# A change to a kernel

A Trainium2 kernel in raw Bass. Each change is traced through the code before it is run; then its result is given, and at the end why.

## The inputs

The reference program's inputs, by name, type and shape:

~~~text
x: float32 [6250, 512]
src: int32 [100000]
dst: int32 [100000]
L0_gnn_W_self1: float32 [512, 512]
L0_gnn_W_neigh1: float32 [512, 512]
L0_gnn_b1: float32 [512]
L0_gnn_W_self2: float32 [512, 512]
L0_gnn_W_neigh2: float32 [512, 512]
L0_gnn_b2: float32 [512]
L0_ffn_Wg: float32 [512, 8]
L0_ffn_W1: float32 [8, 512, 512]
L0_ffn_b1: float32 [8, 512]
L0_ffn_W2: float32 [8, 512, 512]
L0_ffn_b2: float32 [8, 512]
L0_ffn_gamma: float32 [8, 512]
L0_ffn_beta: float32 [8, 512]
~~~

## The kernel

This version passes the check below. Parts that the changes do not touch are left out, as marked.

~~~python
from contextlib import ExitStack
import numpy as np
import concourse.bass as bass
from concourse import mybir
F32 = mybir.dt.float32
F32R = mybir.dt.float32r
I32 = mybir.dt.int32
U32 = mybir.dt.uint32
ALU = mybir.AluOpType
ACT = mybir.ActivationFunctionType
AX = mybir.AxisListType
P = 128
N, D, E = 6250, 512, 100000
NE = 8
KC = D // P
NT = -(-N // P)
LAST = N - P
EPS = 1e-5
G = 9
# ... lines 20 to 24 left out
IDX_AT = {0: 5, 5: 4}
SELW = 3
# ... lines 27 to 35 stand in the diff
def build(nc, x, src, dst, w_self1, w_neigh1, b1, w_self2, w_neigh2, b2, Wg, W1, eb1, W2, eb2, gamma, beta, out):
    xn_d = nc.dram_tensor("xn_scratch", (N, D), F32, kind="Internal").ap()
    h1_d = nc.dram_tensor("h1_scratch", (N, D), F32, kind="Internal").ap()
    x2_d = nc.dram_tensor("x2_scratch", (N, D), F32, kind="Internal").ap()
    disp_d = nc.dram_tensor("dispatch_scratch", (NE * REGION, D), F32, kind="Internal").ap()
    y_d = nc.dram_tensor("expert_out_scratch", (YT * P, D), F32, kind="Internal").ap()
    with ExitStack() as ctx:
        def sem(name):
            return ctx.enter_context(nc.semaphore(name))
        def sbc(c, name, shape, dt=F32):
            return c.enter_context(nc.sbuf_tensor(name, shape, dt))
        def sb(name, shape, dt=F32):
            return sbc(ctx, name, shape, dt)
# ... lines 49 to 51 left out
        iota = sb("iota", [P, P])
# ... lines 53 to 59 left out
        one2 = sb("one2", [2, P], F32R)
        ones_col = sb("ones_col", [P, 2], F32R)
        eps_col = sb("eps_col", [P, 1])
        rsel = sb("rsel", [2, 2])
        rseli = sb("rseli", [2, 2], I32)
# ... lines 65 to 78 stand in the diff
        posi = sb("posi", [P, NT, 2], I32)
        gate = sb("gate", [P, 2, NT])
# ... lines 81 to 113 left out
        with ExitStack() as c2:
# ... lines 115 to 121 left out
            aT = sbc(c2, "aT", [P, 2, KC, P], F32R)
            sT = sbc(c2, "sT", [P, 2, KC, P], F32R)
# ... lines 124 to 127 left out
            xT = sbc(c2, "xT", [P, KC, P])
            deg_m = sbc(c2, "deg_m", [P, 1])
            bst = sbc(c2, "bst", [P, 6])
            mv = sbc(c2, "mv", [P, 2])
            std = sbc(c2, "std", [P, 1])
            rstd = sbc(c2, "rstd", [P, 1])
            nmr = sbc(c2, "nmr", [P, 1])
            lg = sbc(c2, "lg", [P, NE])
            mx8 = sbc(c2, "mx8", [P, NE])
            ix8 = sbc(c2, "ix8", [P, NE], U32)
            e01 = sbc(c2, "e01", [P, 2])
# ... lines 139 to 143 left out
            nrow = sbc(c2, "nrow", [P, NE])
            ti_i = sbc(c2, "ti_i", [P, NE, NT], I32)
# ... lines 146 to 156 stand in the diff
        with ExitStack() as c3:
            m_x = sbc(c3, "m_x", [P, D])
            m_xT = sbc(c3, "m_xT", [P, 2, KC, P], F32R)
            m_h = sbc(c3, "m_h", [P, D])
            m_hT = sbc(c3, "m_hT", [P, 2, KC, P], F32R)
            m_n = sbc(c3, "m_n", [P, D])
            m_ng = sbc(c3, "m_ng", [P, D])
            m_y = sbc(c3, "m_y", [P, D])
            m_bst = sbc(c3, "m_bst", [P, 6])
            m_mv = sbc(c3, "m_mv", [P, 2])
# ... lines 167 to 174 stand in the diff
            c_t = sbc(c4, "c_t", [P, CB, D])
            c_idx = sbc(c4, "c_idx", [P, CB, 2], I32)
        ps = ctx.enter_context(nc.psum_tensor("ps", [P, 8, 512], F32))
        agg_p, deg_p, aT_p, sT_p, dense_p, xT_p, lg_p, pre_p = (ps[:, i, :] for i in range(8))
        mxT_p, mh_p, mhT_p, my_p = (ps[:, i, :] for i in range(4))
# ... lines 180 to 190 left out
        s_edges = sem("s_edges")
        s_tab = sem("s_tab")
# ... lines 193 to 198 stand in the diff
        s_whi = sem("s_whi")
        s_wlo = sem("s_wlo")
        s_passed = sem("s_passed")
        s_bset = sem("s_bset")
        s_const2 = sem("s_const2")
        s_cv2 = sem("s_cv2")
        s_gate = sem("s_gate")
# ... lines 206 to 212 stand in the diff
               "posi scat").split()} for l in range(2)]
        L_rows = [[sem(f"s{l + 1}_rows{k}") for k in range(G)] for l in range(2)]
        s_cnt = sem("s_cnt")
        s_gexp = sem("s_gexp")
        s_zero = sem("s_zero")
        M = {n: sem(f"m_{n}") for n in ("x xT xHi xLo h relu hT hHi hLo y bst mv std r b norm gam out "
# ... lines 219 to 223 left out
        s_cacc = sem("s_cacc")
        s_cout = sem("s_cout")
# ... lines 226 to 235 stand in the diff
                act.activation(wts[par][:, m, 0], w_raw[:, m], ACT.Copy).then_inc(s_whi, 1)
        def weights_lo(dve, n, par):
            for m in range(2):
                dve.wait_ge(s_whi, n * 2 + m + 1)
                dve.tensor_tensor(wts[par][:, m, 1], w_raw[:, m], wts[par][:, m, 0].bitcast(F32),
                                  ALU.subtract).then_inc(s_wlo, 1)
        def alone(eng, semaphore, v):
            eng.wait_ge(semaphore, v)
# ... lines 244 to 256 stand in the diff
                group(g, c0 + 1, t0 + G, {k - G: f for k, f in steps.items() if k >= G})
                with eng.If_lt(eng.to_reg(c0 + 2), eng.to_reg(c1)):
                    with eng.Fori(c0 + 2, c1) as c:
# ... lines 260 to 273 stand in the diff
        def rows_at(t, n):
            return t[start_of(n):start_of(n) + P, :] if isinstance(n, int) else t[bass.ds(n * P, P), :]
        @block.sync
        def _(sp):
# ... lines 278 to 288 left out
            def load_set(n, wa, wb, ba, bb):
                if not (isinstance(n, int) and n == 0):
                    sp.wait_ge(s_wset, n)
# ... lines 292 to 299 stand in the diff
            tail_rows = (E - full) // P
            for j, lst in enumerate((src, dst)):
# ... lines 302 to 319 left out
            for l, own, res_d, res in ((0, xn_d, h1_d, h_t), (1, h1_d, x2_d, x2_t)):
# ... lines 321 to 338 left out
                def store_tile(n):
# ... lines 340 to 342 left out
                    sp.dma_start(rows_at(res_d, n), res[:]).then_inc(S["store"], 16)
# ... lines 344 to 346 left out
                    store_tile(n)
                load_tile(NT - 1)
# ... lines 349 to 391 stand in the diff
                    if not (isinstance(a, int) and a == 0):
                        alone(sp, s_ct, n - CB + 1)
# ... lines 394 to 411 left out
        def _(pool):
# ... lines 413 to 431 left out
            did(pool.affine_select(out=ident[:], in_=ident[:], compare_op=ALU.not_equal, fill=1.0, base=0,
                                   pattern=[[-1, P]], channel_multiplier=1))
            did(pool.memset(upper[:], 1.0), wait=True)
            did(pool.affine_select(out=upper[:], in_=upper[:], compare_op=ALU.is_ge, fill=0.0, base=-1,
                                   pattern=[[1, P]], channel_multiplier=-1))
            did(pool.memset(srcT[:, ET:ETP], 0))
            did(pool.memset(dstT[:, ET:ETP], FAR))
# ... lines 439 to 449 stand in the diff
                        pool.tensor_copy(wts[par][:, m, 0], w_raw[:, m]).then_inc(s_split, 1)
                        alone(pool, s_split, base + 5 * m + 1)
                        pool.tensor_tensor(wts[par][:, m, 1], w_raw[:, m], wts[par][:, m, 0].bitcast(F32),
                                           ALU.subtract).then_inc(s_split, 1)
                    pool.tensor_copy(bias[par][:, m, :], bias_raw[:, m, :]).then_inc(s_split, 1)
                    alone(pool, s_split, base + 5 * m + 3)
                    pool.tensor_scalar(bias_t[:], bias[par][:, m, :].bitcast(F32), rsel[:, 1:2], None,
                                       ALU.mult).then_inc(s_split, 1)
                    pool.tensor_scalar(bias_u[:], bias_raw[:, m, :], rsel[:, 0:1], None,
                                       ALU.mult).then_inc(s_split, 1)
                    alone(pool, s_split, base + 5 * m + 5)
                    pool.tensor_tensor(bias[par][:, m, :], bias_t[:], bias_u[:], ALU.add) \
                        .then_inc(s_wset if m else s_bset, 1)
                    if not m:
                        alone(pool, s_bset, n + 1)
# ... lines 465 to 468 left out
            for l, rows_d in ((0, xn_d), (1, h1_d)):
                S = L[l]
                if l == 0:
                    pool.wait_ge(s_xn, 16 * LN_CH)
                else:
# ... lines 474 to 479 stand in the diff
                        if k in IDX_AT:
                            w = IDX_AT[k]
                            alone(pool, S["hi"], c * G + (k + w))
                            alone(pool, S["lo"], c * G + (k + w))
                            pool.tensor_copy(idx[:, k:k + w], srcT[:, bass.ds(t + k, w)]).then_inc(S["idx"], 1)
                            alone(pool, S["idx"], c * len(IDX_AT) + (1 + (k > 0)))
                        pool.indirect_dma_start(
                            rows[:, k, :], None, rows_d,
                            bass.IndirectOffsetOnAxis(ap=idx[:, k:k + 1], axis=0)).then_inc(L_rows[l][k], 16)
                    run_hooks(hooks, G)
                def scatter(n):
                    alone(pool, S["posi"], n + 1)
                    for j in range(2):
                        pool.indirect_dma_start(
# ... lines 494 to 522 stand in the diff
                    if not (isinstance(a, int) and a == 0):
                        alone(pool, s_cacc, n - CB + 1)
                        alone(pool, s_cy[j], 32 * a)
                    pool.tensor_copy(c_idx[:, j, :], posi[:, n, :] if isinstance(n, int) else
                                     posi[:, bass.ds(n, 1), :].rearrange("p a j -> p (a j)")).then_inc(s_cidx, 1)
# ... lines 528 to 536 left out
        def _(act):
# ... lines 538 to 542 left out
            def ln_norm(c):
# ... lines 544 to 546 left out
                for j in range(LN_ROWS):
                    i = act.activation(ln_out[c % 3][:, j, :], ln_in[c % 3][:, j, :], ACT.Identity,
                                       bias=ln_b[c % 2][:, j:j + 1], scale=ln_r[c % 2][:, j:j + 1])
# ... lines 550 to 558 left out
            for l in range(2):
# ... lines 560 to 564 left out
                def halves(g, c, t, hooks):
# ... lines 566 to 571 left out
                def evac(g):
# ... lines 573 to 576 left out
                    act.activation(agg_s[:], agg_p, ACT.Identity,
                                   scale=rdeg[:, g:g + 1] if isinstance(g, int) else
# ... lines 579 to 588 stand in the diff
                    act.wait_ge(S["store"], n * 16)
                    act.activation(h_t[:], dense_p, ACT.Relu).then_inc(S["res"], 1)
                def sqrt2(n):
                    act.wait_ge(S["mv"], n + 1)
                    act.activation(std[:], mv[:, 1:2], ACT.Sqrt, bias=eps_col[:, 0:1],
                                   scale=1.0).then_inc(S["std"], 1)
                def norm2(n):
                    act.wait_ge(S["nmr"], n + 1)
                    act.wait_ge(S["scat"], n * 32)
                    act.wait_ge(S["xT"], n)
                    act.activation(xn2_t[:], x2_t[:], ACT.Identity, bias=nmr[:, 0:1],
                                   scale=rstd[:, 0:1]).then_inc(S["xn2"], 1)
                def xT_copy(n):
# ... lines 602 to 620 stand in the diff
                act.wait_ge(M["hT"], q)
                act.activation(m_h[:], mh_p, ACT.Relu).then_inc(M["relu"], 1)
            def m_norm(q):
                act.wait_ge(M["mv"], q + 1)
                act.activation(m_std[:], m_mv[:, 1:2], ACT.Sqrt, bias=eps_col[:, 0:1],
                               scale=1.0).then_inc(M["std"], 1)
                act.wait_ge(M["b"], q + 1)
# ... lines 628 to 652 stand in the diff
        def _(dve):
            kv = [0]
# ... lines 655 to 741 left out
            dve.wait_ge(s_tab, TAB_DONE)
            for l in range(2):
# ... lines 744 to 756 stand in the diff
                def tile_iota(g, c0):
                    dve.wait_ge(S["lo"], c0 * G + G)
                    dve.tensor_scalar(iota_g[:], iota[:], start_col[:, bass.ds(g, 1)], None,
                                      ALU.add).then_inc(S["iota"], 1)
                    dve.wait_ge(S["iota"], g + 1)
                def select(g, c, t, hooks):
# ... lines 763 to 775 left out
                def degree(g):
# ... lines 777 to 811 left out
                    dve.tensor_copy(lg[:], lg_p[:, 0:NE]).then_inc(S["lg"], 1)
# ... lines 813 to 818 left out
                    dve.tensor_copy(e01[:], ix8[:, 0:2]).then_inc(S["e01"], 1)
# ... lines 820 to 824 left out
                    dve.tensor_tensor(mask_s[:], mask[:, 0, :], mask[:, 1, :], ALU.add).then_inc(S["msum"], 1)
                def places(n):
# ... lines 827 to 830 left out
                    dve.tensor_tensor(prod[:], mask[:], place[:].unsqueeze(1).to_broadcast([P, 2, NE]),
                                      ALU.mult).then_inc(S["prod"], 1)
                    dve.wait_ge(S["prod"], n + 1)
                    pf = posf[:, n, :] if isinstance(n, int) else posf[:, bass.ds(n, 1), :].rearrange("p a j -> p (a j)")
                    dve.tensor_reduce(out=pf, in_=prod[:], axis=AX.X, op=ALU.add).then_inc(S["pos"], 1)
# ... lines 836 to 845 stand in the diff
                ins.then_inc(s_cnt, 1)
                dve.wait_ge(s_cnt, kc[0])
            dve.wait_ge(L[1]["posi"], NT)
            dve.wait_ge(L[1]["run"], NT)
            cstep(dve.tensor_tensor(gate_d[:], top2[:, 1, :], top2[:, 0, :], ALU.subtract))
            cstep(dve.tensor_copy(tab_rows[:], run[0:1, :]))
# ... lines 852 to 866 stand in the diff
                    lambda: dve.tensor_tensor(
                        pos_c[:], pos_c[:], shift[:, 0:NE - 1].unsqueeze(1).to_broadcast([P, 2 * NT, NE - 1]),
# ... lines 869 to 874 left out
            def x_lo(q):
                dve.wait_ge(M["xHi"], q + 1)
                dve.tensor_tensor(m_xT[:, 1].rearrange("p k n -> p (k n)"), mxT_p,
                                  m_xT[:, 0].rearrange("p k n -> p (k n)").bitcast(F32),
                                  ALU.subtract).then_inc(M["xLo"], 1)
            def h_lo(q):
                dve.wait_ge(M["hHi"], q + 1)
# ... lines 882 to 917 stand in the diff
            dve.reciprocal(gate[:, 0, :], gate_d[:]).then_inc(s_gate, 1)
            dve.wait_ge(s_gate, 2)
            dve.tensor_tensor(gate[:, 1, :], gate_e[:], gate[:, 0, :], ALU.mult).then_inc(s_gate, 1)
# ... lines 921 to 938 left out
        def _(pe):
# ... lines 940 to 948 left out
            pe.wait_ge(s_tab, 17)
# ... lines 950 to 960 stand in the diff
                S = L[l]
                pe.sem_inc(S["seg"], G)
                def opening(g, c0):
                    pe.wait_ge(S["evac"], g)
# ... lines 965 to 967 left out
                def sums(g, c, t, hooks):
# ... lines 969 to 975 left out
                    run_hooks(hooks, G)
                def closing(g):
# ... lines 978 to 1003 stand in the diff
                    for k in range(KC):
                        i = pe.transpose(xT_p[:, k * P:(k + 1) * P], xn2_t[:, k * P:(k + 1) * P], ident[:])
                    i.then_inc(S["xT"], 1)
                def logits(n):
                    pe.wait_ge(S["xTc"], n + 1)
# ... lines 1009 to 1012 left out
                    i.then_inc(S["logit"], 1)
                def prefix(n):
                    pe.wait_ge(S["msum"], n + 1)
# ... lines 1016 to 1024 stand in the diff
                pe.wait_ge(M["xLo"], q)
# ... lines 1026 to 1065 stand in the diff
    import concourse.bacc as bacc
    from concourse.bass_utils import run_bass_kernel_spmd
    nc = bacc.Bacc("TRN2", target_bir_lowering=False, num_devices=1)
    arrays, args = {}, []
    for name in _INS:
        a = np.ascontiguousarray(inputs[name])
        arrays[f"in_{name}"] = a
        args.append(nc.dram_tensor(f"in_{name}", a.shape, mybir.dt.from_np(a.dtype), kind="ExternalInput").ap())
    args.append(nc.dram_tensor("out_0", (N, D), F32, kind="ExternalOutput").ap())
# ... lines 1075 to 1077 left out
~~~

## The check

Each version is built for the chip and then run in the instruction-level simulator with its race detector on. The run must end, and the outputs must be finite and agree with the reference within bounds. A version can fail by a data race, a semaphore race, a deadlock, NaN or inf, wrong values, a read of memory that it has not written, or a refusal by the build. The simulator fills memory that was never written with NaN and refuses most reads of bytes that still belong to an earlier tile.

## Change 1, to the kernel above

~~~diff
--- before.py
+++ after.py
@@ -27,9 +27,9 @@
 LN_ROWS = 4
 LN_CH = -(-N // (P * LN_ROWS))
 WSPLIT_AT = (6, 10)
-MIN_TILES = 3
-REGION = NT * P + MIN_TILES * P
-YT = 2 * NT + NE * MIN_TILES + 1
+REGION = (NT + 1) * P
+YT = 2 * NT + NE + 1
+TQ = YT + 1
 CB = 7
 def start_of(g):
     return min(g * P, LAST)
@@ -65,14 +65,19 @@
         tab_first = sb("tab_first", [1, NT], I32)
         tab_group = sb("tab_group", [1, NT + 1], I32)
         tab_tiles = sb("tab_tiles", [1, NE + 1], I32)
-        tab_last = sb("tab_last", [1, NE], I32)
+        tab_end = sb("tab_end", [1, 2], I32)
+        tab_row = sb("tab_row", [1, TQ], I32)
+        tab_par = sb("tab_par", [1, TQ], I32)
+        tab_set = sb("tab_set", [1, TQ], I32)
         tab_rows = sb("tab_rows", [1, NE], I32)
-        wts = [sb(f"wts{i}", [P, 2, 2, KC, D], F32R) for i in range(2)]
+        wts_all = sb("wts", [P, 4, 2, KC, D], F32R)
+        wts = [wts_all[:, 2 * i:2 * i + 2] for i in range(2)]
         w_raw = sb("w_raw", [P, 2, KC, D])
         bias_raw = sb("bias_raw", [2, 2, D])
         bias_t = sb("bias_t", [2, D])
         bias_u = sb("bias_u", [2, D])
-        bias = [sb(f"bias{i}", [2, 2, D], F32R) for i in range(2)]
+        bias_all = sb("bias", [2, 4, D], F32R)
+        bias = [bias_all[:, 2 * i:2 * i + 2] for i in range(2)]
         wg_s = sb("wg_s", [P, KC, NE])
         top2 = sb("top2", [P, 2, NT])
         posf = sb("posf", [P, NT, 2])
@@ -146,11 +151,18 @@
             ti = sbc(c2, "ti", [P, NE, NT])
             ti_c = sbc(c2, "ti_c", [P, NE, NT])
             ntile = sbc(c2, "ntile", [P, NE])
-            ntile2 = sbc(c2, "ntile2", [P, NE])
             shift = sbc(c2, "shift", [P, NE])
             pos_c = sbc(c2, "pos_c", [P, 2 * NT, NE - 1])
             pos_s = sbc(c2, "pos_s", [P, 2 * NT])
             tcum = sbc(c2, "tcum", [1, NE + 1])
+            tq_i = sbc(c2, "tq_i", [1, TQ], I32)
+            tq = sbc(c2, "tq", [1, TQ])
+            t_cmp, t_val = (rows[0:1, i:i + 2, :].rearrange("p a d -> p (a d)")[:, 0:TQ * NE]
+                            .rearrange("p (q e) -> p q e", e=NE) for i in (0, 2))
+            t_e = sbc(c2, "t_e", [1, TQ])
+            t_in = sbc(c2, "t_in", [1, TQ])
+            t_row = sbc(c2, "t_row", [1, TQ])
+            sign = sbc(c2, "sign", [1, NE])
             ebase_i = sbc(c2, "ebase_i", [P, NE], I32)
             ebase = sbc(c2, "ebase", [P, NE])
             zrow = sbc(c2, "zrow", [P, D])
@@ -167,8 +179,8 @@
             m_std = sbc(c3, "m_std", [P, 1])
             m_r = sbc(c3, "m_r", [P, 1])
             m_b = sbc(c3, "m_b", [P, 1])
-            gam = [sbc(c3, f"gam{i}", [P, D]) for i in range(2)]
-            bet = [sbc(c3, f"bet{i}", [P, D]) for i in range(2)]
+            gam = sbc(c3, "gam", [P, 2, D])
+            bet = sbc(c3, "bet", [P, 2, D])
         with ExitStack() as c4:
             c_y = sbc(c4, "c_y", [P, CB, 2, D])
             c_x = sbc(c4, "c_x", [P, CB, D])
@@ -193,6 +205,8 @@
         s_tabT = sem("s_tabT")
         s_raw = sem("s_raw")
         s_brow = sem("s_brow")
+        s_raw_p = sem("s_raw_p")
+        s_brow_p = sem("s_brow_p")
         s_split = sem("s_split")
         s_wset = sem("s_wset")
         s_wg = sem("s_wg")
@@ -206,7 +220,7 @@
         s_place = sem("s_place")
         s_yzero = sem("s_yzero")
         names = ("iota idx hi lo seg node rdeg0 rdeg evac aggT aggHi aggLo self selfT selfHi "
-                 "selfLo dense res store xt bst mv std rstd nmr xn2 xT xTc logit lg mx ix e01 m0 m1 msum pref "
+                 "selfLo selfUsed dense res store xt bst mv std rstd nmr xn2 xT xTc logit lg mx ix e01 m0 m1 msum pref "
                  "place run prod pos posi scat").split()
         L = [{n: sem(f"s{l + 1}_{n}") for n in names if l == 1 or n not in
               ("xt bst mv std rstd nmr xn2 xT xTc logit lg mx ix e01 m0 m1 msum pref place run prod pos "
@@ -226,10 +240,14 @@
         s_out = sem("s_out")
         CONST, CONSTV = 17, 11
         TAB_DONE = 23
-        CNT_DONE = 17
+        CNT_DONE = 28
         block = ctx.enter_context(nc.Block())
         def value(eng, cell, top):
             return eng.value_load(cell, min_val=0, max_val=top)
+        def all_tiles(eng):
+            return eng.value_load(tab_tiles[0:1, NE:NE + 1], min_val=2 * NT, max_val=YT - 1)
+        def last_but_one(eng):
+            return eng.value_load(tab_end[0:1, 0:1], min_val=2 * NT - 2, max_val=YT - 3)
         def weights_hi(act, n, par):
             act.wait_ge(s_raw, n * 32 + 32)
             for m in range(2):
@@ -244,13 +262,14 @@
             eng.sem_inc(s_passed, 1)
         def within(v, top):
             return v if isinstance(v, int) else v.with_bounds(min_val=0, max_val=top)
-        def layer(eng, group, hooks, opening=None, tail=None, lag=1):
-            def tile(g, prev):
+        def layer(eng, group, hooks, opening=None, tail=None):
+            back = max([d for fs in hooks.values() for _, d in fs] + [0])
+            def tile(g):
                 at = (lambda t, i: t[0:1, i:i + 1]) if isinstance(g, int) else (lambda t, i: t[0:1, bass.ds(i, 1)])
                 c0 = value(eng, at(tab_group, g), NT * MAXG)
                 c1 = value(eng, at(tab_group, g + 1), NT * MAXG)
                 t0 = value(eng, at(tab_first, g), ET)
-                steps = {k: [(f, prev) for f in fs] for k, fs in hooks.items()} if prev is not None else {}
+                steps = {k: [(f, g - d) for f, d in fs if not isinstance(g, int) or g >= d] for k, fs in hooks.items()}
                 if opening:
                     opening(g, c0)
                 group(g, c0, t0, {k: f for k, f in steps.items() if k < G})
@@ -260,14 +279,15 @@
                         group(g, c, within(t0 + (c - c0) * G, ETP - G), {})
                 if tail:
                     tail(g)
-            for g in range(lag):
-                tile(g, None)
-            with eng.Fori(lag, NT) as g:
-                tile(g, g - lag)
-            for n in range(NT - lag, NT):
+            for g in range(back + 1):
+                tile(g)
+            with eng.Fori(back + 1, NT) as g:
+                tile(g)
+            for g in range(NT, NT + back):
                 for k in sorted(hooks):
-                    for f in hooks[k]:
-                        f(n)
+                    for f, d in hooks[k]:
+                        if g - d < NT:
+                            f(g - d)
         def run_hooks(hooks, k):
             for f, n in hooks.get(k, []):
                 f(n)
@@ -292,8 +312,7 @@
                 sp.dma_start(w_raw[:, 0], wa.rearrange("(k p) n -> p k n", p=P)).then_inc(s_raw, 16)
                 sp.dma_start(w_raw[:, 1], wb.rearrange("(k p) n -> p k n", p=P)).then_inc(s_raw, 16)
                 for j, b in enumerate((ba, bb)):
-                    for q in range(2):
-                        sp.dma_start(bias_raw[q:q + 1, j, :], b).then_inc(s_brow, 16)
+                    sp.dma_start(bias_raw[:, j, :], b.to_broadcast([2, D])).then_inc(s_brow, 16)
             load_chunk(0)
             sp.wait_ge(s_pad, 2)
             full = (EB - 1) * EP * P
@@ -349,43 +368,34 @@
                 sp.wait_ge(S["res"], NT - 1)
                 sp.dma_start(res_d[(NT - 2) * P:(NT - 1) * P, :], res[:]).then_inc(S["store"], 16)
                 store_tile(NT - 1)
-            def expert_set(n, e, par):
-                at = (lambda t: t[e:e + 1]) if isinstance(e, int) else (lambda t: t[bass.ds(e, 1)])
-                if not (isinstance(n, int) and n == 2):
-                    load_set(n, at(W1).rearrange("a k n -> (a k) n"), at(W2).rearrange("a k n -> (a k) n"),
-                             at(eb1), at(eb2))
-                for t, d in ((gam[par], gamma), (bet[par], beta)):
-                    sp.dma_start(t[:], at(d).to_broadcast([P, D])).then_inc(M["aff"], 16)
             sp.wait_ge(L[1]["scat"], 32 * NT)
             sp.wait_ge(s_cnt, CNT_DONE)
             for e in range(NE):
                 r = value(sp, tab_rows[0:1, e:e + 1], (NE - 1) * REGION + NT * P)
-                for j in range(MIN_TILES):
-                    sp.dma_start(disp_d[bass.ds(r + j * P, P), :], zrow[:]).then_inc(s_zero, 16)
-            expert_set(2, 0, 0)
-            sp.wait_ge(s_zero, 16 * MIN_TILES * NE)
-            sp.wait_ge(s_place, 5)
-            def load_x(q, row):
+                sp.dma_start(disp_d[bass.ds(r, P), :], zrow[:]).then_inc(s_zero, 16)
+            sp.wait_ge(s_zero, 16 * NE)
+            def load_x(q):
+                row = value(sp, tab_row[0:1, q:q + 1] if isinstance(q, int) else tab_row[0:1, bass.ds(q, 1)],
+                            NE * REGION - P)
                 if not (isinstance(q, int) and q == 0):
                     sp.wait_ge(M["xT"], q)
                 sp.dma_start(m_x[:], disp_d[bass.ds(row, P), :]).then_inc(M["x"], 16)
-            with sp.Fori(0, NE // 2) as e2:
-                for par in range(2):
-                    e = e2 * 2 + par
-                    q0 = value(sp, tab_tiles[0:1, bass.ds(e, 1)], YT - 1)
-                    q1 = value(sp, tab_tiles[0:1, bass.ds(e + 1, 1)], YT - 1)
-                    load_x(q0, e * REGION)
-                    load_x(q0 + 1, e * REGION + P)
-                    nxt = within(e + 1 - ((e + 1) // NE), NE - 1)
-                    alone(sp, M["out"], q0)
-                    expert_set(e + 3, nxt, 1 - par)
-                    with sp.Fori(q0 + 2, q1) as q:
-                        load_x(q, within(e * REGION + (q - q0) * P, NE * REGION - P))
-            qT = value(sp, tab_tiles[0:1, NE:NE + 1], YT - 1)
-            load_x(qT, 0)
+            def store_y(q):
+                alone(sp, M["out"], q + 1)
+                sp.dma_start(y_d[q * P:(q + 1) * P, :] if isinstance(q, int) else y_d[bass.ds(q * P, P), :],
+                             m_y[:]).then_inc(M["store"], 16)
+            qT = all_tiles(sp)
+            load_x(0)
+            load_x(1)
+            load_x(2)
+            with sp.Fori(2, qT) as q:
+                load_x(q + 1)
+                store_y(q - 2)
+            qe = last_but_one(sp)
+            store_y(qe)
+            store_y(qe + 1)
             alone(sp, M["store"], qT * 16)
             alone(sp, M["xLo"], qT + 1)
-            sp.wait_ge(M["aff"], 32 * (NE + 1))
             def combine_loads(a):
                 for j in range(CB):
                     n = a * CB + j
@@ -439,11 +449,16 @@
             did(pool.memset(zero_row[:].bitcast(F32), 0.0))
             assert k[0] == CONST
             def split_set(n, par):
-                pool.wait_ge(s_raw, n * 32 + 32)
-                alone(pool, s_brow, n * 64 + 64)
+                early = isinstance(n, int) and n < 3
+                if early:
+                    pool.wait_ge(s_raw, n * 32 + 32)
+                    pool.wait_ge(s_brow, n * 32 + 32)
+                else:
+                    alone(pool, s_raw_p, (n - 2) * 32)
+                    alone(pool, s_brow_p, (n - 2) * 32)
                 base = n * 10
                 for m in range(2):
-                    if isinstance(n, int) and n < 3:
+                    if early:
                         pool.wait_ge(s_wlo, n * 2 + m + 1)
                         pool.sem_inc(s_split, 2)
                     else:
@@ -474,6 +489,7 @@
                     pool.wait_ge(L[0]["store"], 16 * NT)
                     pool.iota(ebase_i[:], pattern=[[REGION, NE]], base=0, channel_multiplier=0).then_inc(s_const2, 1)
                     pool.iota(ti_i[:], pattern=[[0, NE], [P, NT]], base=0, channel_multiplier=0).then_inc(s_const2, 1)
+                    pool.iota(tq_i[:], pattern=[[1, TQ]], base=0, channel_multiplier=0).then_inc(s_const2, 1)
                 def gathers(g, c, t, hooks):
                     for k in range(G):
                         run_hooks(hooks, k)
@@ -494,29 +510,46 @@
                             disp_d, bass.IndirectOffsetOnAxis(ap=pos_now[:, j:j + 1], axis=0),
                             xn2_t[:], None) \
                             .then_inc(S["scat"], 16)
-                layer(pool, gathers, {3: [scatter]} if l == 1 else {}, lag=2)
+                layer(pool, gathers, {16: [(scatter, 2)]} if l == 1 else {})
+            def load_expert(n, e, par):
+                at = (lambda t: t[e:e + 1]) if isinstance(e, int) else (lambda t: t[bass.ds(e, 1)])
+                for m, w in enumerate((W1, W2)):
+                    pool.dma_start(w_raw[:, m], at(w).rearrange("a (k p) n -> p (a k) n", p=P)).then_inc(s_raw_p, 16)
+                for m, b in enumerate((eb1, eb2)):
+                    pool.dma_start(bias_raw[:, m, :], at(b).to_broadcast([2, D])).then_inc(s_brow_p, 16)
+                affine(e, par)
+            def affine(e, par):
+                at = (lambda t: t[e:e + 1]) if isinstance(e, int) else (lambda t: t[bass.ds(e, 1)])
+                for t, d in ((gam, gamma), (bet, beta)):
+                    pool.dma_start(t[:, par], at(d).to_broadcast([P, D])).then_inc(M["aff"], 16)
+            pool.wait_ge(L[1]["evac"], NT)
+            pool.wait_ge(L[1]["scat"], 32 * NT)
+            pool.wait_ge(s_cnt, CNT_DONE)
+            affine(0, 0)
+            pool.wait_ge(M["aff"], 32)
+            split_set(2, 0)
+            load_expert(3, 1, 1)
             pool.wait_ge(L[1]["dense"], NT)
-            pool.wait_ge(s_cnt, CNT_DONE)
-            split_set(2, 0)
+            pool.wait_ge(M["aff"], 64)
             split_set(3, 1)
-            qT = value(pool, tab_tiles[0:1, NE:NE + 1], YT - 1)
-            with pool.Fori(1, YT - qT + 1) as j:
-                pool.dma_start(y_d[bass.ds(within((qT + j - 1) * P, (YT - 1) * P), P), :], zrow[:]) \
-                    .then_inc(s_yzero, 16)
-                alone(pool, s_yzero, j * 16)
+            qT = all_tiles(pool)
+            with pool.Fori(qT, YT) as j:
+                pool.dma_start(y_d[bass.ds(j * P, P), :], zrow[:]).then_inc(s_yzero, 16)
+            rest = pool.value_load(tab_end[0:1, 1:2], min_val=1, max_val=YT - 2 * NT)
+            alone(pool, s_yzero, rest * 16)
             with pool.Fori(1, NE // 2) as e2:
                 for par in range(2):
                     e = e2 * 2 + par
                     q = value(pool, tab_tiles[0:1, bass.ds(within(e - 1, NE), 1)], YT - 1)
-                    alone(pool, M["y"], q)
+                    alone(pool, M["y"], q + 1)
+                    alone(pool, M["out"], q + 1)
+                    load_expert(e + 2, e, par)
+                    alone(pool, M["aff"], e * 32 + 32)
                     split_set(e + 2, par)
-            split_last = NE + 2
-            pool.wait_ge(s_raw, split_last * 32 + 32)
-            pool.wait_ge(s_brow, split_last * 64 + 64)
-            qT = value(pool, tab_tiles[0:1, NE:NE + 1], YT - 1)
+            qT = all_tiles(pool)
             alone(pool, M["store"], qT * 16)
             alone(pool, M["xLo"], qT + 1)
-            pool.wait_ge(s_place, 5)
+            pool.wait_ge(s_place, 4)
             def combine_gathers(a):
                 for j in range(CB):
                     n = a * CB + j
@@ -579,10 +612,11 @@
                                    rdeg[:, bass.ds(g, 1)]).then_inc(S["evac"], 1)
                 def self_hi(n):
                     act.wait_ge(S["selfT"], n + 1)
-                    act.wait_ge(S["dense"], n)
+                    act.wait_ge(S["selfUsed"], n)
                     act.activation(sT[:, 0].rearrange("p k n -> p (k n)"), sT_p, ACT.Copy).then_inc(S["selfHi"], 1)
                 def agg_hi(n):
                     act.wait_ge(S["aggT"], n + 1)
+                    act.wait_ge(S["dense"], n)
                     act.activation(aT[:, 0].rearrange("p k n -> p (k n)"), aT_p, ACT.Copy).then_inc(S["aggHi"], 1)
                 def relu(n):
                     act.wait_ge(S["dense"], n + 1)
@@ -602,19 +636,19 @@
                     act.wait_ge(S["xT"], n + 1)
                     act.wait_ge(S["logit"], n)
                     act.activation(xT[:].rearrange("p k n -> p (k n)"), xT_p, ACT.Copy).then_inc(S["xTc"], 1)
-                hooks = {1: [self_hi], 2: [agg_hi]}
+                hooks = {2: [(evac, 1)], 4: [(agg_hi, 1)], 11: [(self_hi, 0)]}
                 if l == 0:
-                    hooks[11] = [relu]
+                    hooks[10] = [(relu, 1)]
                 else:
-                    hooks.update({11: [sqrt2], 12: [norm2], 14: [xT_copy]})
-                layer(act, halves, hooks, tail=evac)
+                    hooks.update({12: [(sqrt2, 1)], 15: [(norm2, 1)], 17: [(xT_copy, 1)]})
+                layer(act, halves, hooks)
             def x_hi(q):
                 act.wait_ge(M["xT"], q + 1)
                 act.wait_ge(M["h"], q)
                 act.activation(m_xT[:, 0].rearrange("p k n -> p (k n)"), mxT_p, ACT.Copy).then_inc(M["xHi"], 1)
             def h_hi(q):
                 act.wait_ge(M["hT"], q + 1)
-                act.wait_ge(M["y"], q)
+                act.wait_ge(M["y"], q + 1)
                 act.activation(m_hT[:, 0].rearrange("p k n -> p (k n)"), mhT_p, ACT.Copy).then_inc(M["hHi"], 1)
             def m_relu(q):
                 act.wait_ge(M["h"], q + 1)
@@ -628,25 +662,24 @@
                 act.wait_ge(M["gam"], q)
                 act.activation(m_n[:], my_p, ACT.Identity, bias=m_b[:, 0:1],
                                scale=m_r[:, 0:1]).then_inc(M["norm"], 1)
-                act.wait_ge(M["out"], q + 1)
-                act.dma_start(y_d[bass.ds(q * P, P), :], m_y[:]).then_inc(M["store"], 16)
             act.wait_ge(s_cnt, CNT_DONE)
+            qT = all_tiles(act)
             x_hi(0)
-            with act.Fori(0, NE // 2) as e2:
-                for par in range(2):
-                    e = e2 * 2 + par
-                    q0 = value(act, tab_tiles[0:1, bass.ds(e, 1)], YT - 1)
-                    q1 = value(act, tab_tiles[0:1, bass.ds(e + 1, 1)], YT - 1)
-                    ql = value(act, tab_last[0:1, bass.ds(e, 1)], YT - 1)
-                    m_relu(q0)
-                    x_hi(q0 + 1)
-                    with act.Fori(q0 + 1, q1) as q:
-                        h_hi(q - 1)
-                        m_relu(q)
-                        x_hi(q + 1)
-                        m_norm(q - 1)
-                    h_hi(ql)
-                    m_norm(ql)
+            def tile_m(q):
+                if not isinstance(q, int) or q >= 1:
+                    h_hi(q - 1)
+                if not isinstance(q, int) or q >= 2:
+                    m_norm(q - 2)
+                m_relu(q)
+                x_hi(q + 1)
+            for q in range(3):
+                tile_m(q)
+            with act.Fori(3, qT) as q:
+                tile_m(q)
+            qe = last_but_one(act)
+            h_hi(qe + 1)
+            m_norm(qe)
+            m_norm(qe + 1)
             act.wait_ge(s_cnt, 1)
             act.activation(gate_e[:], gate_d[:], ACT.Exp).then_inc(s_gexp, 1)
         @block.vector
@@ -744,13 +777,16 @@
                 S = L[l]
                 dve.wait_ge(s_ln_out, LN_CH)
                 if l == 1:
-                    dve.wait_ge(s_const2, 2)
+                    dve.wait_ge(s_const2, 3)
                     dve.tensor_copy(ebase[:], ebase_i[:]).then_inc(s_cv2, 1)
                     dve.tensor_copy(ti[:], ti_i[:]).then_inc(s_cv2, 1)
+                    dve.tensor_copy(tq[:], tq_i[:]).then_inc(s_cv2, 1)
                     dve.memset(zrow[:], 0.0).then_inc(s_cv2, 1)
-                    dve.wait_ge(s_cv2, 3)
+                    for e in range(NE):
+                        dve.memset(sign[:, e:e + 1], 1.0 - 2.0 * (e % 2)).then_inc(s_cv2, 1)
+                    dve.wait_ge(s_cv2, 4 + NE)
                     dve.tensor_copy(run[:], ebase[:]).then_inc(s_cv2, 1)
-                    dve.wait_ge(s_cv2, 4)
+                    dve.wait_ge(s_cv2, 5 + NE)
                 if l == 1:
                     weights_lo(dve, 2, 0)
                 dve.sem_inc(S["lo"], G)
@@ -836,10 +872,13 @@
                     dve.wait_ge(S["pos"], n + 1)
                     alone(dve, S["scat"], n * 32)
                     dve.tensor_copy(pos_now[:], pf).then_inc(S["posi"], 1)
-                hooks = {1: [self_lo], 2: [agg_lo]}
-                if l == 1:
-                    hooks.update({10: [residual], 11: [scales], 15: [top_two], 17: [places]})
-                layer(dve, select, hooks, opening=tile_iota, tail=degree if l == 0 else None)
+                hooks = {4: [(agg_lo, 1)], 12: [(self_lo, 0)]}
+                if l == 0:
+                    hooks[1] = [(degree, 1)]
+                else:
+                    hooks.update({10: [(residual, 1)], 12: [(self_lo, 0), (scales, 1)], 2: [(top_two, 2)],
+                                  6: [(places, 2)]})
+                layer(dve, select, hooks, opening=tile_iota)
             kc = [0]
             def cstep(ins):
                 kc[0] += 1
@@ -852,15 +891,29 @@
             cstep(dve.tensor_tensor(nrow[:], run[:], ebase[:], ALU.subtract))
             cstep(dve.tensor_tensor(ti_c[:], ti[:], nrow[:].unsqueeze(2).to_broadcast([P, NE, NT]), ALU.is_lt))
             cstep(dve.tensor_reduce(out=ntile[:], in_=ti_c[:], axis=AX.X, op=ALU.add))
-            cstep(dve.tensor_scalar(ntile2[:], ntile[:], float(MIN_TILES), None, ALU.max))
             cstep(dve.memset(tcum[:], 0.0))
             for e in range(NE):
-                cstep(dve.tensor_tensor(tcum[:, e + 1:e + 2], tcum[:, e:e + 1], ntile2[0:1, e:e + 1], ALU.add))
+                cstep(dve.tensor_tensor(tcum[:, e + 1:e + 2], tcum[:, e:e + 1], ntile[0:1, e:e + 1], ALU.add))
             cstep(dve.tensor_copy(tab_tiles[:], tcum[:]))
-            cstep(dve.tensor_scalar(tab_last[:], tcum[:, 1:NE + 1], -1.0, None, ALU.add))
+            cstep(dve.tensor_scalar(tab_end[:, 0:1], tcum[:, NE:NE + 1], -2.0, None, ALU.add))
+            cstep(dve.tensor_scalar(tab_end[:, 1:2], tcum[:, NE:NE + 1], -1.0, float(YT), ALU.mult, ALU.add))
+            cstep(dve.tensor_scalar(shift[:], ntile[:], float(P), float(REGION), ALU.mult, ALU.subtract))
+            over_q = lambda a: a.unsqueeze(1).to_broadcast([1, TQ, NE])
+            cstep(dve.tensor_tensor(t_cmp, tq[:].unsqueeze(2).to_broadcast([1, TQ, NE]), over_q(tcum[:, 1:NE + 1]),
+                                    ALU.is_ge))
+            cstep(dve.tensor_reduce(out=t_e[:], in_=t_cmp, axis=AX.X, op=ALU.add))
+            cstep(dve.tensor_scalar(tab_set[:], t_e[:], 3.0, None, ALU.add))
+            cstep(dve.tensor_tensor(t_val, t_cmp, over_q(sign[:]), ALU.mult))
+            cstep(dve.tensor_reduce(out=t_row[:], in_=t_val, axis=AX.X, op=ALU.add))
+            cstep(dve.tensor_copy(tab_par[:], t_row[:]))
+            cstep(dve.tensor_tensor(t_val, t_cmp, over_q(shift[0:1, :]), ALU.mult))
+            cstep(dve.tensor_reduce(out=t_row[:], in_=t_val, axis=AX.X, op=ALU.add))
+            cstep(dve.scalar_tensor_tensor(out=t_row[:], in0=tq[:], scalar=float(P), in1=t_row[:], op0=ALU.mult,
+                                           op1=ALU.subtract))
+            cstep(dve.scalar_tensor_tensor(out=tab_row[:], in0=t_e[:], scalar=float(NE), in1=t_row[:], op0=ALU.is_lt,
+                                           op1=ALU.mult))
             assert kc[0] == CNT_DONE
             for i, ins in enumerate((
-                    lambda: dve.tensor_scalar(shift[:], ntile2[:], float(P), float(REGION), ALU.mult, ALU.subtract),
                     lambda: dve.tensor_tensor(
                         pos_c[:], posf[:].rearrange("p n j -> p (n j)").unsqueeze(2).to_broadcast([P, 2 * NT, NE - 1]),
                         ebase[:, 1:NE].unsqueeze(1).to_broadcast([P, 2 * NT, NE - 1]), ALU.is_ge),
@@ -882,36 +935,55 @@
                 dve.tensor_tensor(m_hT[:, 1].rearrange("p k n -> p (k n)"), mhT_p,
                                   m_hT[:, 0].rearrange("p k n -> p (k n)").bitcast(F32),
                                   ALU.subtract).then_inc(M["hLo"], 1)
-            def y_norm(q, par):
-                dve.wait_ge(M["y"], q + 1)
+            def m_stats(q):
+                dve.wait_ge(M["y"], q + 2)
                 dve.bn_stats(m_bst[:], my_p).then_inc(M["bst"], 1)
                 alone(dve, M["bst"], q + 1)
                 dve.bn_aggr(m_mv[:], m_bst[:]).then_inc(M["mv"], 1)
+            def m_scales(q):
                 dve.wait_ge(M["std"], q + 1)
                 dve.reciprocal(m_r[:], m_std[:]).then_inc(M["r"], 1)
                 dve.wait_ge(M["r"], q + 1)
                 dve.scalar_tensor_tensor(out=m_b[:], in0=m_mv[:, 0:1], scalar=-1.0, in1=m_r[:],
                                          op0=ALU.mult, op1=ALU.mult).then_inc(M["b"], 1)
+            def m_affine(q, par, sets):
+                alone(dve, s_wset, sets)
+                at = lambda t: t[:, bass.ds(par, 1), :].rearrange("p a d -> p (a d)")
                 dve.wait_ge(M["norm"], q + 1)
-                dve.tensor_tensor(m_ng[:], m_n[:], gam[par][:], ALU.mult).then_inc(M["gam"], 1)
+                dve.tensor_tensor(m_ng[:], m_n[:], at(gam), ALU.mult).then_inc(M["gam"], 1)
                 dve.wait_ge(M["gam"], q + 1)
                 dve.wait_ge(M["store"], q * 16)
-                dve.tensor_tensor(m_y[:], m_ng[:], bet[par][:], ALU.add).then_inc(M["out"], 1)
+                dve.tensor_tensor(m_y[:], m_ng[:], at(bet), ALU.add).then_inc(M["out"], 1)
+            def of_tile(eng, table, q, top):
+                return value(eng, table[0:1, q:q + 1] if isinstance(q, int) else table[0:1, bass.ds(q, 1)], top)
+            dve.sem_inc(M["out"], 1)
+            qT = all_tiles(dve)
             x_lo(0)
-            with dve.Fori(0, NE // 2) as e2:
-                for par in range(2):
-                    e = e2 * 2 + par
-                    q0 = value(dve, tab_tiles[0:1, bass.ds(e, 1)], YT - 1)
-                    q1 = value(dve, tab_tiles[0:1, bass.ds(e + 1, 1)], YT - 1)
-                    ql = value(dve, tab_last[0:1, bass.ds(e, 1)], YT - 1)
-                    x_lo(q0 + 1)
-                    dve.wait_ge(M["aff"], e * 32 + 32)
-                    with dve.Fori(q0 + 1, q1) as q:
-                        h_lo(q - 1)
-                        x_lo(q + 1)
-                        y_norm(q - 1, par)
-                    h_lo(ql)
-                    y_norm(ql, par)
+            def tile_m(q):
+                if not isinstance(q, int) or q >= 2:
+                    par = of_tile(dve, tab_par, q - 2, 1)
+                    sets = of_tile(dve, tab_set, q - 2, NE + 3)
+                    m_stats(q - 2)
+                if not isinstance(q, int) or q >= 1:
+                    h_lo(q - 1)
+                if not isinstance(q, int) or q >= 2:
+                    m_scales(q - 2)
+                    m_affine(q - 2, par, sets)
+                x_lo(q + 1)
+            for q in range(3):
+                tile_m(q)
+            with dve.Fori(3, qT) as q:
+                tile_m(q)
+            qe = last_but_one(dve)
+            for i in range(2):
+                q = qe + i
+                par = of_tile(dve, tab_par, q, 1)
+                sets = of_tile(dve, tab_set, q, NE + 3)
+                m_stats(q)
+                if i == 0:
+                    h_lo(qe + 1)
+                m_scales(q)
+                m_affine(q, par, sets)
             dve.wait_ge(s_gexp, 1)
             dve.tensor_scalar(gate_d[:], gate_e[:], 1.0, None, ALU.add).then_inc(s_gate, 1)
             dve.wait_ge(s_gate, 1)
@@ -950,11 +1022,11 @@
             pe.matmul(ps[0:1, 5, 0:NT + 1], n_g2[:, 0:1], upper[0:NT, 0:NT + 1], start=True, stop=True)
             pe.matmul(ps[0:1, 5, P:P + NT], first_g[:, 0:1], ident[0:NT, 0:NT], start=True, stop=True) \
                 .then_inc(s_tabT, 1)
-            def product(out_ap, w, m, lhs, last=None, stop=False):
-                for k in range(KC):
+            def product(out_ap, w, lhs, chunks, stop):
+                for k in chunks:
                     for a, b in ((0, 0), (1, 0), (0, 1)):
-                        fin = k == KC - 1 and (a, b) == (0, 1)
-                        i = pe.matmul(out_ap, lhs[:, a, k, :], w[:, m, b, k, :], start=False, stop=stop and fin)
+                        i = pe.matmul(out_ap, lhs[:, a, k, :], w[:, b, k, :], start=False,
+                                      stop=stop and k == chunks[-1] and (a, b) == (0, 1))
                 return i
             pe.wait_ge(s_tab, TAB_DONE)
             for l in range(2):
@@ -978,26 +1050,33 @@
                     if l == 0:
                         pe.matmul(deg_p[:, 0:2], zero2[:], zero_row[:, 0:2], start=False, stop=True)
                     pe.matmul(agg_p, zero2[:], zero_row[:], start=False, stop=True).then_inc(S["node"], 1)
-                def transposes(n):
+                def self_t_t(n):
                     pe.wait_ge(S["self"], n * 16 + 16)
                     pe.wait_ge(S["selfLo"], n)
                     for k in range(KC):
                         i = pe.transpose(sT_p[:, k * P:(k + 1) * P], self_t[:, k * P:(k + 1) * P], ident[:])
                     i.then_inc(S["selfT"], 1)
+                def agg_t(n):
                     pe.wait_ge(S["evac"], n + 1)
                     pe.wait_ge(S["aggLo"], n)
                     for k in range(KC):
                         i = pe.transpose(aT_p[:, k * P:(k + 1) * P], agg_s[:, k * P:(k + 1) * P], ident[:])
                     i.then_inc(S["aggT"], 1)
-                def dense_self(n):
-                    pe.wait_ge(S["res"], n)
-                    pe.wait_ge(s_wset, l + 1)
-                    pe.matmul(dense_p, one2[:], bias[l][:, 0, :], start=True, stop=False)
-                    pe.wait_ge(S["selfLo"], n + 1)
-                    product(dense_p, wts[l], 1, sT)
-                def dense_neigh(n):
-                    pe.wait_ge(S["aggLo"], n + 1)
-                    product(dense_p, wts[l], 0, aT, stop=True).then_inc(S["dense"], 1)
+                def dense(k):
+                    def step(n):
+                        if k == 0:
+                            pe.wait_ge(S["res"], n)
+                            pe.wait_ge(s_wset, l + 1)
+                            pe.matmul(dense_p, one2[:], bias[l][:, 0, :], start=True, stop=False)
+                            pe.wait_ge(S["selfLo"], n + 1)
+                        if k == KC:
+                            pe.wait_ge(S["aggLo"], n + 1)
+                        i = product(dense_p, wts[l][:, 1 - k // KC], sT if k < KC else aT, (k % KC,), k == 2 * KC - 1)
+                        if k == KC - 1:
+                            i.then_inc(S["selfUsed"], 1)
+                        if k == 2 * KC - 1:
+                            i.then_inc(S["dense"], 1)
+                    return step
                 def xT_t(n):
                     pe.wait_ge(S["xn2"], n + 1)
                     pe.wait_ge(S["xTc"], n)
@@ -1016,9 +1095,12 @@
                     pe.wait_ge(S["run"], n)
                     pe.matmul(pre_p[:, 0:NE], upper[:], mask_s[:], start=True, stop=True)
                     pe.matmul(pre_p[:, NE:2 * NE], onesq[:], mask_s[:], start=True, stop=True).then_inc(S["pref"], 1)
-                hooks = {0: [transposes], 2: [dense_self], 5: [dense_neigh]}
+                hooks = {k + 1: [(dense(k), 1)] for k in range(2 * KC)}
+                hooks[0] = [(agg_t, 1)]
+                hooks[9] = [(self_t_t, 0)]
                 if l == 1:
-                    hooks.update({13: [xT_t], 15: [logits], 16: [prefix]})
+                    hooks[3].append((prefix, 2))
+                    hooks.update({14: [(xT_t, 1)], 17: [(logits, 1)]})
                 layer(pe, sums, hooks, opening=opening, tail=closing)
             def x_t_m(q):
                 pe.wait_ge(M["x"], q * 16 + 16)
@@ -1026,40 +1108,49 @@
                 for k in range(KC):
                     i = pe.transpose(mxT_p[:, k * P:(k + 1) * P], m_x[:, k * P:(k + 1) * P], ident[:])
                 i.then_inc(M["xT"], 1)
-            def mm1(q, par):
+            def mm1(q, w):
                 pe.wait_ge(M["relu"], q)
-                pe.matmul(mh_p, one2[:], bias[par][:, 0, :], start=True, stop=False)
+                pe.matmul(mh_p, one2[:], w[1][:, 0, :], start=True, stop=False)
                 pe.wait_ge(M["xLo"], q + 1)
-                product(mh_p, wts[par], 0, m_xT, stop=True).then_inc(M["h"], 1)
+                product(mh_p, w[0][:, 0], m_xT, range(KC), True).then_inc(M["h"], 1)
             def h_t_m(q):
                 pe.wait_ge(M["relu"], q + 1)
                 pe.wait_ge(M["hLo"], q)
                 for k in range(KC):
                     i = pe.transpose(mhT_p[:, k * P:(k + 1) * P], m_h[:, k * P:(k + 1) * P], ident[:])
                 i.then_inc(M["hT"], 1)
-            def mm2(q, par):
+            def mm2(q, w):
                 pe.wait_ge(M["norm"], q)
-                pe.matmul(my_p, one2[:], bias[par][:, 1, :], start=True, stop=False)
+                pe.matmul(my_p, one2[:], w[1][:, 1, :], start=True, stop=False)
                 pe.wait_ge(M["hLo"], q + 1)
-                product(my_p, wts[par], 1, m_hT, stop=True).then_inc(M["y"], 1)
+                product(my_p, w[0][:, 1], m_hT, range(KC), True).then_inc(M["y"], 1)
+            def of_tile(table, q, top):
+                return value(pe, table[0:1, q:q + 1] if isinstance(q, int) else table[0:1, bass.ds(q, 1)], top)
+            def weights_of(q):
+                par = of_tile(tab_par, q, 1)
+                return wts_all[:, bass.ds(par * 2, 2)], bias_all[:, bass.ds(par * 2, 2)]
             pe.wait_ge(s_cnt, CNT_DONE)
+            pe.sem_inc(M["y"], 1)
+            qT = all_tiles(pe)
             x_t_m(0)
-            with pe.Fori(0, NE // 2) as e2:
-                for par in range(2):
-                    e = e2 * 2 + par
-                    q0 = value(pe, tab_tiles[0:1, bass.ds(e, 1)], YT - 1)
-                    q1 = value(pe, tab_tiles[0:1, bass.ds(e + 1, 1)], YT - 1)
-                    ql = value(pe, tab_last[0:1, bass.ds(e, 1)], YT - 1)
-                    pe.wait_ge(s_wset, e + 3)
-                    mm1(q0, par)
-                    x_t_m(q0 + 1)
-                    with pe.Fori(q0 + 1, q1) as q:
-                        h_t_m(q - 1)
-                        mm1(q, par)
-                        x_t_m(q + 1)
-                        mm2(q - 1, par)
-                    h_t_m(ql)
-                    mm2(ql, par)
+            def tile_m(q):
+                sets, w = of_tile(tab_set, q, NE + 3), weights_of(q)
+                if not isinstance(q, int) or q >= 1:
+                    w_before = weights_of(q - 1)
+                    h_t_m(q - 1)
+                pe.wait_ge(s_wset, sets)
+                mm1(q, w)
+                x_t_m(q + 1)
+                if not isinstance(q, int) or q >= 1:
+                    mm2(q - 1, w_before)
+            for q in range(2):
+                tile_m(q)
+            with pe.Fori(2, qT) as q:
+                tile_m(q)
+            ql = last_but_one(pe) + 1
+            w = weights_of(ql)
+            h_t_m(ql)
+            mm2(ql, w)
 _INS = ['x', 'src', 'dst', 'L0_gnn_W_self1', 'L0_gnn_W_neigh1', 'L0_gnn_b1', 'L0_gnn_W_self2', 'L0_gnn_W_neigh2',
         'L0_gnn_b2', 'L0_ffn_Wg', 'L0_ffn_W1', 'L0_ffn_b1', 'L0_ffn_W2', 'L0_ffn_b2', 'L0_ffn_gamma', 'L0_ffn_beta']
 def kernel(**inputs):
~~~

### Trace

1. Hunks in order.
- Constants: `MIN_TILES` goes; REGION=(49+1)*128=6400, YT=107, TQ=108.
- Tables: `tab_end`, `tab_row`, `tab_par`, `tab_set`; `wts_all` and `bias_all` are sliced per parity.
- c2: `tq`, `t_cmp`/`t_val` over `rows`, `t_e`, `t_row`, `sign`. c3: `gam` and `bet` become [P,2,D].
- Semaphores: `s_raw_p`, `s_brow_p`, `selfUsed`; CNT_DONE=28.
- `layer`: per-hook delay in place of `lag`.
- sp: one broadcast bias DMA; flat tile loop; `store_y` moves here from the Scalar queue.
- Pool: `load_expert`, `affine`, changed zeroing and `split_set` waits.
- Act, DVE, PE: finer hooks in the layers; a flat expert loop two tiles deep; `M["y"]` and `M["out"]` each get one extra increment.

2. Does the count reach CNT_DONE? The steps are gate_d, tab_rows, nrow, ti_c, ntile and the memset (6), 8 sums, tab_tiles, 2 tab_end, shift, then t_cmp, t_e, tab_set, t_val, t_row, tab_par, t_val, t_row and two scalar_tensor_tensor (10). 6+8+1+2+1+10=28. `s_place` loses its shift step, so 5 becomes 4, as the Pool wait says.

3. Are the table values right? `t_e` counts experts whose end is at or below q, so it is the expert of tile q. `tab_set`=e+3, and set n=e+2 leaves `s_wset` at e+3. The signs sum to e mod 2. `tab_row` = q*128 - sum(ntile*128 - 6400) = e*6400 + (q - first)*128; for q=qT, `is_lt` gives 0. `t_cmp` needs 108*8=864 floats of a 1024-float pair of rows, so it fits.

4. Do the delayed layer hooks deadlock? PE at g runs agg_t(g-1), dense(g-1) at k=1..8, self_t_t(g) at 9. Act runs evac(g-1) at 2, agg_hi(g-1) at 4, self_hi(g) at 11. PE's `opening(g)` needs evac(g-1), which Act reaches after two halves of g; those use buffers freed by group g-1. In layer 1, norm2(g-1) at 15 waits for scat (g-1)*32, meaning scatter(g-2), issued by Pool at 16 of the same g. That scatter needs places(g-2) at DVE hook 6 and prefix(g-2) at PE hook 3, both earlier than hook 15. Pool reaches its k=7 of the second group after gathers whose buffers need only the previous group. No cycle appears. The epilogue g=49 and 50 runs top_two, places, prefix and scatter for tiles 47 and 48; nothing is dropped.

5. Is sT overwritten early? `self_hi` waits `selfUsed` n, incremented on the fourth self chunk's last matmul. aT is held by `act.wait_ge(S["dense"], n)` in `agg_hi`. The Trainium skill's tensor-engine page has matmuls completing in program order, so the last matmul's increment covers the earlier chunks.

6. Pool loads: set 3 overwrites `w_raw` after split_set(2), which waits `s_wlo`; its bias reads end at `base + 5 * m + 5`. Set n waits `s_raw_p` (n-2)*32, so 32 for n=3. `aff` reaches e*32+32 after affine(e). For e=2, weights of parity 0 are replaced once `M["y"]` >= q+1 and `M["out"]` >= q+1, with q=tab_tiles[1]. Here the +1 equals the preloaded increment: q tiles done means a count of q+1. Whether `gam` overlaps a c2 tensor still in use by the `s_place` steps depends on the left-out allocations; it cannot be settled here.

7. So what do the biased counts require elsewhere? For `M["y"]`: `pe.sem_inc(M["y"], 1)`, then mm2(q) makes it q+2. `m_stats` waits q+2: correct. `h_hi` waits q+1, i.e. mm2(q-1) finished with m_hT: correct.
For `M["out"]`: `dve.sem_inc(M["out"], 1)`, then m_affine(0) makes 2 and m_affine(q) makes q+2. Pool's q+1 for "tiles 0..q-1 done" agrees. But `store_y` has `alone(sp, M["out"], q + 1)`. For tile q that is met after m_affine(q-1), one short.

8. Does another line order the store? Run sp: load_x(0), (1), (2), then at q=2 load_x(3) and store_y(0). load_x(3) waits `M["xT"]` >= 3, i.e. x_t_m(2), which PE issues in tile_m(1) before `mm2(q - 1, w_before)` for tile 0. m_affine(0) sits in DVE's tile_m(2), behind `m_stats(0)` waiting y >= 2, which is mm2(0). So load_x(3) gives no order after m_affine(0). store_y(0) then waits out >= 1, which the preload alone meets. The DMA reads `m_y` with m_affine(0) not yet ordered before it.

9. Does the writer hold back? m_affine(q) has `dve.wait_ge(M["store"], q * 16)`. For q=0 this is 0, so m_affine(0) may write `m_y` while store 0 reads it. For q=1 it waits only for store 0. At a middle tile, store 20 may go at out=21, after m_affine(19); m_affine(20) needs store >= 320, stores 0..19, so store 20 and m_affine(20) are again unordered. The last two, qe and qe+1, have the same gap. Every tile has an unordered read and write of `m_y`.

10. What else would the error produce? Store 0 takes bytes no one has written as `m_y`, and later tiles can carry the previous tile's result. Whether the c2 bytes beneath read as finite, NaN or refused depends on left-out allocations. The missing order holds regardless of those bytes.

11. Remaining places: zeroing runs from qT to YT-1 with `rest` = YT-qT DMAs, counted by `rest * 16`. `alone(sp, M["store"], qT * 16)` covers all stores by total. load_x reaches tile qT, and x_t_m, x_hi and x_lo all consume it. PSUM banks 0 to 3 keep one writer each, with readers waited for.

12. Weighing: the tables, layers and weight sets hold on the printed lines. `M["out"]` was raised by one while `store_y` kept the unbiased q+1, so the DMA read of `m_y` and VectorE's write of the same tile are unordered from tile 0 on. This is there on every schedule. A read of unwritten bytes or wrong rows is a consequence that could be reported instead. The forecast is a data race on `m_y`.

Verdict before the run: it fails with a data race (chance of passing: 4 in 100).

### Result

The version read memory that it had not written, or went out of bounds.

~~~text
RuntimeError: Attempt to read data for sbuf tensor m_y (id: 135) accessed memory that's potentially conflicting with
  - rows (line 46, 
~~~

## Trying a fix

Step 7 found it, steps 8 and 10 its effect: store 0 reads `m_y` (id: 135) before VectorE first writes it, over bytes of the earlier `rows`. Line 46 is that tensor's allocation, by the `sbc` helper; the message is cut there. The wait needs `q + 2`; the Pool wait is right.

~~~diff
--- before.py
+++ after.py
@@ -382,5 +382,5 @@
                 sp.dma_start(m_x[:], disp_d[bass.ds(row, P), :]).then_inc(M["x"], 16)
             def store_y(q):
-                alone(sp, M["out"], q + 1)
+                alone(sp, M["out"], q + 2)
                 sp.dma_start(y_d[q * P:(q + 1) * P, :] if isinstance(q, int) else y_d[bass.ds(q * P, P), :],
                              m_y[:]).then_inc(M["store"], 16)
~~~

Tile q's final add brings `M["out"]` to q+2, so each store now follows its own write, and `m_affine(q + 1)` waits for that store. The last wait asks for qT+1, exactly the total. `load_x(q + 1)` is issued before `store_y(q - 2)`, so the pipeline has its input and no cycle appears. The remaining risk is a hidden fault, such as the removed `s_place` wait before loads into reused memory. Chance of passing: 85 in 100.

The patched version passed the check.

The passing run bears out `q + 2`: each store now waits for its own tile's add. The patch cures the fault and gives up no part of the change; the overlap that it removes was the unsafe one. The two stores after the loop use the same line, and the check reported no other wait. That the removed `s_place` wait hid a fault was not borne out by the check; the patched version was not run on a chip.

## Why change 1 failed

The rule comes from the check and the code: most reads are refused while their bytes still belong to an earlier tile, and a wait orders a read after a write only if the count it asks for cannot be met without that write. Before the change nothing was added to `M["out"]` in advance, so `act.wait_ge(M["out"], q + 1)` needed tile q's own add.

A chip would be harmed: each store may send the previous tile's result or leftover bytes to `y_d`. The engines synchronise only through semaphores, as the Trainium skill's architecture page states.

The trace in hindsight. Steps 7 to 9 found the true cause, and the run of the patched version bears them out. The wrong forecast is in step 12: "The forecast is a data race on `m_y`." It assumed that the unordered pair would be reported before the read itself was judged.

Step 10 was wrong to count finite bytes among the outcomes of a read before any write: the printed check says that the simulator fills memory that was never written with NaN and "refuses most reads of bytes that still belong to an earlier tile". The left-out allocations decide only between these two. Step 8 had shown that the first wait needs no write at all, and the first read would normally run ahead of m_affine(0), which sits behind mm2(0), statistics and norm. Since `m_y` has no earlier writer in the printed code, that read meets never-written or inherited bytes whichever buffer lies beneath, so a refused or unwritten read was the likelier report at tile 0.

To carry over. When a semaphore gets an extra starting increment, recount every wait on it, the moved ones too. If the first wait that is to order a read after its write is met by that increment alone, the buffer has no earlier writer and the read runs ahead of the write, expect an unwritten or stale read at the first trip before a race report.
